# A change to a kernel

A Trainium2 kernel in Tile for eight cores. Each change is traced through the code before it is run; then its result is given, and at the end why.

## The inputs

From the reference program:

~~~python
kernel_name = 'mk_conv_preact_d1_conv_nhwc16_r2_6c1e6b'
_drawn_inputs = setup_float32
def setup_float32(seed: int=0):
    np.random.seed(seed)
    _w = jnp.asarray
    def _rec_inputs():
        import jax
        import jax.numpy as jnp
        _gk = jax.random.key(0)
        x = -0.0002928 + 1 * jax.random.normal(jax.random.fold_in(_gk, 1), (8, 256, 32, 16), jnp.float32)
        return x
    x = _rec_inputs()
    def _L0_conv_setup():
        import jax, jax.numpy as jnp
        import numpy as np
        B, S, C_IN, M = (8, 256, 32, 16)
        C_OUT, N_HEADS = (32, 8)
        C_H = C_OUT * N_HEADS
        def _mv_linear(x, W, b):
            return jnp.einsum('oc,bscm->bsom', W, x) + b[None, None, :, None]
        key = jax.random.key(0)
        ks = jax.random.split(key, 9)
        scale = 0.02
        return {'x': jax.random.normal(ks[0], (B, S, C_IN, M), dtype=jnp.float32), 'Wq': jax.random.normal(ks[1], (C_H, C_IN), dtype=jnp.float32) * scale, 'bq': jnp.zeros((C_H,), dtype=jnp.float32), 'Wk': jax.random.normal(ks[2], (C_H, C_IN), dtype=jnp.float32) * scale, 'bk': jnp.zeros((C_H,), dtype=jnp.float32), 'Wv': jax.random.normal(ks[3], (C_H, C_IN), dtype=jnp.float32) * scale, 'bv': jnp.zeros((C_H,), dtype=jnp.float32), 'Wo': jax.random.normal(ks[4], (C_OUT, C_H), dtype=jnp.float32) * scale, 'bo': jnp.zeros((C_OUT,), dtype=jnp.float32)}
    _L0_conv_all = _L0_conv_setup()
    _L0_conv_in = {k: v for k, v in _L0_conv_all.items() if k in ('Wq', 'bq', 'Wk', 'bk', 'Wv', 'bv', 'Wo', 'bo')}
    del _L0_conv_all
    return {'x': x, 'L0_conv_Wq': _L0_conv_in['Wq'], 'L0_conv_bq': _L0_conv_in['bq'], 'L0_conv_Wk': _L0_conv_in['Wk'], 'L0_conv_bk': _L0_conv_in['bk'], 'L0_conv_Wv': _L0_conv_in['Wv'], 'L0_conv_bv': _L0_conv_in['bv'], 'L0_conv_Wo': _L0_conv_in['Wo'], 'L0_conv_bo': _L0_conv_in['bo']}
def setup_float32(seed=0):
    import zlib
    import numpy as np
    out = dict(_drawn_inputs(seed))
    spreads = {'L0_conv_bq': (0.0, 0.388),
     'L0_conv_bk': (0.0, 0.338),
     'L0_conv_bv': (0.0, 0.1),
     'L0_conv_bo': (0.0, 0.1)}
    factors = {'L0_conv_Wq': 8.0, 'L0_conv_Wk': 3.111}
    for name, (base, spread) in spreads.items():
        noise = np.random.default_rng([zlib.crc32(name.encode()), seed]).standard_normal(out[name].shape)
        drawn = base * np.exp(spread * noise) if base else spread * noise
        out[name] = jnp.asarray(drawn.astype(out[name].dtype))
    for name, factor in factors.items():
        out[name] = (out[name] * factor).astype(out[name].dtype)
    return out
def setup_inputs():
    return {k: jnp.asarray(v).astype(jnp.bfloat16) for k, v in setup_float32(0).items()}
~~~

## The kernel

This version passes the check below.

~~~python
import concourse.bass as bass
import concourse.tile as tile
from concourse import mybir
from concourse.masks import make_identity
BF = mybir.dt.bfloat16
F32 = mybir.dt.float32
I32 = mybir.dt.int32
ALU = mybir.AluOpType
ACT = mybir.ActivationFunctionType
AX = mybir.AxisListType
def input_shard_spec():
    return {"x": (None, None, None, ("core_a", "core_b", "hbm"))}
def kernel(tc, ins, outs):
    nc = tc.nc
    x, out = ins["x"], outs[0]
    Wq, Wk, Wv, Wo = (ins["L0_conv_W" + k] for k in "qkvo")
    bq, bk, bv, bo = (ins["L0_conv_b" + k] for k in "qkvo")
    NB, G = 8, 4
    with (
        tc.sbuf_pool(name="const", bufs=1) as cp,
        tc.sbuf_pool(name="work", bufs=2) as wp,
        tc.psum_pool(name="pqk", bufs=2) as pqk,
        tc.psum_pool(name="pg", bufs=1) as ppg,
        tc.psum_pool(name="pt", bufs=1) as ppt,
        tc.psum_pool(name="pc", bufs=2) as ppc,
    ):
        x_sb = cp.tile([128, NB, 2, 64], BF, name="x_sb")
        xv = x.rearrange("b (p s) c m -> p b (s c m)", p=128)
        x_dst = x_sb[:].rearrange("p b s f -> p b (s f)")
        nc.sync.dma_start(out=x_dst[:, 0:2], in_=xv[:, 0:2])
        nc.sync.dma_start(out=x_dst[:, 2:8], in_=xv[:, 2:8])
        wq_in = cp.tile([128, 2, 32], BF, name="wq_in")
        wk_in = cp.tile([128, 2, 32], BF, name="wk_in")
        wv_in = cp.tile([128, 2, 32], BF, name="wv_in")
        wo_in = cp.tile([32, 256], BF, name="wo_in")
        b_in = cp.tile([128, 3, 2], BF, name="b_in")
        bo_in = cp.tile([1, 32], BF, name="bo_in")
        nc.scalar.dma_start(out=wk_in[:], in_=Wk.rearrange("(p h) c -> p h c", h=2))
        nc.gpsimd.dma_start(out=wq_in[:], in_=Wq.rearrange("(p h) c -> p h c", h=2))
        nc.scalar.dma_start(out=b_in[:, 0], in_=bk.rearrange("(p h) -> p h", h=2))
        nc.gpsimd.dma_start(out=b_in[:, 1], in_=bq.rearrange("(p h) -> p h", h=2))
        nc.sync.dma_start(out=wv_in[:], in_=Wv.rearrange("(p h) c -> p h c", h=2))
        nc.sync.dma_start(out=wo_in[:], in_=Wo[:, :])
        nc.sync.dma_start(out=b_in[:, 2], in_=bv.rearrange("(p h) -> p h", h=2))
        nc.sync.dma_start(out=bo_in[:], in_=bo[None, :])
        ident = cp.tile([128, 128], BF, name="ident")
        make_identity(nc, ident[:])
        avg = cp.tile([128, 128], F32, name="avg")
        nc.vector.memset(avg[:], 1.0 / 256.0)
        par = cp.tile([66, 66], I32, name="par")
        nc.gpsimd.iota(par[:], pattern=[[1, 66]], base=0, channel_multiplier=1)
        par2 = cp.tile([66, 66], I32, name="par2")
        nc.vector.tensor_scalar(par2[:], par[:], 1, None, op0=ALU.bitwise_and)
        mask = cp.tile([66, 66], F32, name="mask")
        nc.vector.tensor_scalar(mask[:], par2[:], -1.0, 1.0, op0=ALU.mult, op1=ALU.add)
        sel = cp.tile([1, 66], BF, name="sel")
        nc.vector.memset(sel[:], 0.0)
        nc.vector.memset(sel[:, 64:66], 1.0)
        xn = cp.tile([128, NB, 2, 66], BF, name="xn")
        nc.vector.memset(xn[:, :, :, 64:66], 1.0)
        bo4 = cp.tile([1, 4, 32], BF, name="bo4")
        nc.gpsimd.tensor_copy(out=bo4[:], in_=bo_in[:].unsqueeze(1).to_broadcast([1, 4, 32]))
        def dup(w_in, bias, name):
            w2 = cp.tile([128, 2, 66], BF, name=name)
            for h in range(2):
                nc.gpsimd.tensor_copy(
                    out=w2[:, h, 0:64].rearrange("p (c m) -> p c m", m=2),
                    in_=w_in[:, h].unsqueeze(2).to_broadcast([128, 32, 2]),
                )
            nc.gpsimd.tensor_copy(
                out=w2[:, :, 64:66], in_=bias.unsqueeze(2).to_broadcast([128, 2, 2])
            )
            return w2
        wk2 = dup(wk_in, b_in[:, 0], "wk2")
        wq2 = dup(wq_in, b_in[:, 1], "wq2")
        wv2 = dup(wv_in, b_in[:, 2], "wv2")
        wkT = cp.tile([66, 256], BF, name="wkT")
        ps = ppc.tile([66, 256], BF, name="pc")
        for h in range(2):
            nc.tensor.transpose(ps[:, h * 128 : (h + 1) * 128], wk2[:, h, :], ident[:])
        nc.scalar.copy(out=wkT[:], in_=ps[:])
        wqT = cp.tile([66, 2, 256], BF, name="wqT")
        ps = ppc.tile([66, 256], BF, name="pc")
        for h in range(2):
            nc.tensor.transpose(ps[:, h * 128 : (h + 1) * 128], wq2[:, h, :], ident[:])
        for m in range(2):
            nc.scalar.activation(out=wqT[:, m], in_=ps[:], func=ACT.Copy, scale=mask[:, m : m + 1])
        woT = cp.tile([128, 2, 32], BF, name="woT")
        ps = ppc.tile([128, 2, 32], BF, name="pc")
        wo_v = wo_in[:].rearrange("o (p h) -> o h p", h=2)
        for h in range(2):
            nc.tensor.transpose(ps[:, h], wo_v[:, h], ident[0:32, 0:32])
        nc.scalar.copy(out=woT[:], in_=ps[:])
        scale = cp.tile([128, NB], F32, name="scale")
        shift = cp.tile([128, NB], F32, name="shift")
        for lo, hi in ((0, 2), (2, 8)):
            n = hi - lo
            st = cp.tile([128, n, 2, 3], F32, name=f"st{lo}")
            for b in range(lo, hi):
                nc.vector.bn_stats(
                    out=st[:, b - lo].rearrange("p e k -> p (e k)"),
                    in_=x_sb[:, b].rearrange("p s f -> p (s f)"),
                )
            mt = cp.tile([128, 2, 2, n], F32, name=f"mt{lo}")
            mean = st[:, :, :, 1].rearrange("p b e -> p e b")
            m2 = st[:, :, :, 2].rearrange("p b e -> p e b")
            sq = cp.tile([128, 2, n], F32, name=f"sq{lo}")
            nc.vector.tensor_copy(out=mt[:, :, 0], in_=mean)
            nc.vector.tensor_tensor(out=sq[:], in0=mt[:, :, 0], in1=mt[:, :, 0], op=ALU.mult)
            nc.vector.scalar_tensor_tensor(
                out=mt[:, :, 1], in0=m2, scalar=1.0 / 64.0, in1=sq[:], op0=ALU.mult, op1=ALU.add
            )
            pst = ppg.tile([128, 2, n], F32, name="pg")
            for e in range(2):
                nc.tensor.matmul(pst[:], avg[:], mt[:, e], start=(e == 0), stop=(e == 1))
            ms = cp.tile([128, 2, n], F32, name=f"ms{lo}")
            nc.vector.tensor_copy(out=ms[:], in_=pst[:])
            msq = cp.tile([128, n], F32, name=f"msq{lo}")
            nc.vector.tensor_tensor(out=msq[:], in0=ms[:, 0], in1=ms[:, 0], op=ALU.mult)
            var = cp.tile([128, n], F32, name=f"var{lo}")
            nc.vector.tensor_tensor(out=var[:], in0=ms[:, 1], in1=msq[:], op=ALU.subtract)
            vare = cp.tile([128, n], F32, name=f"vare{lo}")
            nc.vector.tensor_scalar(vare[:], var[:], 0.0, 1e-5, op0=ALU.max, op1=ALU.add)
            lnv = cp.tile([128, n], F32, name=f"lnv{lo}")
            nc.scalar.activation(out=lnv[:], in_=vare[:], func=ACT.Ln)
            nc.scalar.activation(out=scale[:, lo:hi], in_=lnv[:], func=ACT.Exp, scale=-0.5)
            nc.vector.scalar_tensor_tensor(
                out=shift[:, lo:hi], in0=ms[:, 0], scalar=-1.0, in1=scale[:, lo:hi],
                op0=ALU.mult, op1=ALU.mult,
            )
            for b in range(lo, hi):
                eng = nc.vector if b < 2 else nc.gpsimd
                eng.tensor_scalar(
                    xn[:, b, :, 0:64], x_sb[:, b], scale[:, b : b + 1], shift[:, b : b + 1],
                    op0=ALU.mult, op1=ALU.add,
                )
        y_all = cp.tile([128, G, 8, 256], BF, name="y_all")
        yo = cp.tile([128, G, 4, 32, 8, 2], BF, name="yo")
        with tc.collective(replica_groups=[list(range(8))], shared_outs=[y_all[:]], sems=G) as cc:
            for g in range(G):
                pg = ppg.tile([66, 2, 66], F32, name="pg")
                for i in range(2):
                    for s in range(2):
                        a = xn[:, 2 * g + i, s, :]
                        nc.tensor.matmul(pg[:, i], a, a, start=(s == 0), stop=(s == 1))
                gm = wp.tile([66, 2, 66], BF, name="gm")
                nc.vector.tensor_tensor(
                    out=gm[:], in0=pg[:], in1=mask[:].unsqueeze(1).to_broadcast([66, 2, 66]), op=ALU.mult
                )
                pt = ppt.tile([66, 2, 256], F32, name="pt")
                for i in range(2):
                    nc.tensor.matmul(pt[:, i], gm[:, i], wkT[:], start=True, stop=True)
                t_sb = wp.tile([66, 2, 256], BF, name="t_sb")
                nc.scalar.copy(out=t_sb[:], in_=pt[:])
                ptx = ppt.tile([66, 2, 2, 128], BF, name="pt")
                for i in range(2):
                    for s in range(2):
                        nc.tensor.transpose(ptx[:, i, s], xn[:, 2 * g + i, s, :], ident[:])
                xnT = wp.tile([66, 2, 2, 128], BF, name="xnT")
                nc.vector.tensor_copy(out=xnT[:], in_=ptx[:])
                pc = ppc.tile([128, 512], F32, name="pc")
                cs = pc[:, 0:8].rearrange("p (b m k) -> p b m k", b=2, m=2)
                wf = pc[0:66, 16:144]
                fin = pc[:, 144:400].rearrange("p (b s f) -> p b s f", b=2, s=2)
                for i in range(2):
                    qk = pqk.tile([128, 4, 256], F32, name="qk")
                    for m in range(2):
                        for h in range(2):
                            nc.tensor.matmul(
                                qk[:, 2 * m + h], wqT[:, m, h * 128 : (h + 1) * 128], t_sb[:, i],
                                start=True, stop=True,
                            )
                    nm = wp.tile([128, 4], F32, name="nm")
                    nc.vector.tensor_reduce(out=nm[:], in_=qk[:], axis=AX.X, op=ALU.max, negate=True)
                    e = wp.tile([128, 4, 256], BF, name="e")
                    rs = wp.tile([128, 4], F32, name="rs")
                    for j in range(4):
                        nc.scalar.activation(
                            out=e[:, j], in_=qk[:, j], func=ACT.Exp, bias=nm[:, j : j + 1],
                            accum_out=rs[:, j : j + 1],
                        )
                    r32 = wp.tile([128, 4], F32, name="r32")
                    nc.vector.reciprocal(out=r32[:], in_=rs[:])
                    r = wp.tile([128, 4], BF, name="r")
                    nc.gpsimd.tensor_copy(out=r[:], in_=r32[:])
                    for m in range(2):
                        for k in range(2):
                            for h in range(2):
                                j = 2 * m + h
                                nc.tensor.matmul(
                                    cs[:, i, m, k : k + 1], e[:, j, k * 128 : (k + 1) * 128], r[:, j : j + 1],
                                    start=(h == 0), stop=(h == 1),
                                )
                wos = wp.tile([128, 4, 2, 32], BF, name="wos")
                nc.vector.tensor_tensor(
                    out=wos[:],
                    in0=woT[:].unsqueeze(1).to_broadcast([128, 4, 2, 32]),
                    in1=cs.rearrange("p b m k -> p (b m) k").unsqueeze(3).to_broadcast([128, 4, 2, 32]),
                    op=ALU.mult,
                )
                wfv = wf.rearrange("p (a o) -> p a o", o=32)
                for k in range(2):
                    nc.tensor.matmul(wfv, wv2[:, k, :], wos[:, :, k, :], start=(k == 0), stop=False)
                nc.tensor.matmul(wfv, sel[:], bo4[:], start=False, stop=True)
                wb = wp.tile([66, 2, 32, 2], BF, name="wb")
                nc.vector.tensor_tensor(
                    out=wb[:].rearrange("p b o m -> p b m o"),
                    in0=wf.rearrange("p (b m o) -> p b m o", b=2, m=2),
                    in1=mask[:, 0:2].unsqueeze(1).unsqueeze(3).to_broadcast([66, 2, 2, 32]),
                    op=ALU.mult,
                )
                for i in range(2):
                    for s in range(2):
                        nc.tensor.matmul(
                            fin[:, i, s], xnT[:, i, s], wb[:, i].rearrange("p o m -> p (o m)"),
                            start=True, stop=True,
                        )
                y = wp.tile([128, 2, 2, 64], BF, name="y", bufs=G)
                nc.vector.tensor_tensor(out=y[:], in0=fin, in1=x_sb[:, 2 * g : 2 * g + 2], op=ALU.add)
                cc.remote_dma_broadcast_einops(
                    y_all[:, g], y[:].rearrange("p b s f -> p (b s f)"), remote_sem=cc.sems[g],
                    repeat="R p f -> S p R f",
                )
                cc.wait_inc(cc.sems[g], 16, acquire=[y_all[:, g]])
                src = y_all[:, g].bitcast(F32).rearrange("p r (q c) -> p q c r", q=4)
                dst = yo[:, g].rearrange("p q c r m -> p q (c r m)").bitcast(F32).rearrange(
                    "p q (c r) -> p q c r", r=8)
                for q in range(4):
                    eng = nc.gpsimd if (g < 3 or q == 0) else nc.vector
                    eng.tensor_copy(out=dst[:, q], in_=src[:, q])
                nc.sync.dma_start(
                    out=out[2 * g : 2 * g + 2].rearrange("b (p s) c m -> p b (s c m)", p=128),
                    in_=yo[:, g].rearrange("p (b s) c r m -> p b (s c r m)", b=2),
                )
~~~

## The check

Each version is built for the chip and then run in the instruction-level simulator with its race detector on. The run must end, and the outputs must be finite and agree with the reference within bounds. A version can fail by a data race, a semaphore race, a deadlock, NaN or inf, wrong values, a read of memory that it has not written, or a refusal by the build. The simulator fills memory that was never written with NaN and refuses most reads of bytes that still belong to an earlier tile. Tile gives a tile its slot at its first write; tiles of one tag take their slots in the order in which the code first writes them, while other ready work may be reordered; a deadlock over slots is found when the kernel is built. The race detector takes semaphore waits and drains, with what follows from them, as order. Queue order serves between TensorE's matmuls and transposes, except in the row-tile case below; on another engine it does not order a compute instruction's write after an earlier compute instruction's read, whatever the distance. It also counts as data races, when nothing orders them, two engines on one PSUM bank and 32-partition quadrant, reads included; two matmuls from different row tiles of one tiling mode into one bank and quadrant; and two Pool instructions in which different Q7 cores both read or both write the same 16 partitions, the cores being counted from each operand's start partition. A wait on an engine's compute instruction covers its earlier compute instructions. Most reads of SBUF or PSUM bytes last written under another tensor's name are refused, padding included.

## Change 1, to the kernel above

~~~diff
--- before.py
+++ after.py
@@ -8,6 +8,8 @@
 ALU = mybir.AluOpType
 ACT = mybir.ActivationFunctionType
 AX = mybir.AxisListType
+ENG = mybir.EngineType
+EPS = 1e-5
 def input_shard_spec():
     return {"x": (None, None, None, ("core_a", "core_b", "hbm"))}
 def kernel(tc, ins, outs):
@@ -15,53 +17,101 @@
     x, out = ins["x"], outs[0]
     Wq, Wk, Wv, Wo = (ins["L0_conv_W" + k] for k in "qkvo")
     bq, bk, bv, bo = (ins["L0_conv_b" + k] for k in "qkvo")
-    NB, G = 8, 4
+    NB = 8
+    groups = [(0, 2), (2, 4), (4, 6), (6, 7), (7, 8)]
+    group_of = {b: gi for gi, (lo, hi) in enumerate(groups) for b in range(lo, hi)}
     with (
         tc.sbuf_pool(name="const", bufs=1) as cp,
         tc.sbuf_pool(name="work", bufs=2) as wp,
-        tc.psum_pool(name="pqk", bufs=2) as pqk,
+        tc.psum_pool(name="pqk", bufs=4) as pqk,
         tc.psum_pool(name="pg", bufs=1) as ppg,
         tc.psum_pool(name="pt", bufs=1) as ppt,
         tc.psum_pool(name="pc", bufs=2) as ppc,
+        tc.manual_schedule(engines={ENG.PE, ENG.Activation, ENG.DVE, ENG.Pool, ENG.SP}),
     ):
         x_sb = cp.tile([128, NB, 2, 64], BF, name="x_sb")
         xv = x.rearrange("b (p s) c m -> p b (s c m)", p=128)
         x_dst = x_sb[:].rearrange("p b s f -> p b (s f)")
-        nc.sync.dma_start(out=x_dst[:, 0:2], in_=xv[:, 0:2])
-        nc.sync.dma_start(out=x_dst[:, 2:8], in_=xv[:, 2:8])
         wq_in = cp.tile([128, 2, 32], BF, name="wq_in")
         wk_in = cp.tile([128, 2, 32], BF, name="wk_in")
         wv_in = cp.tile([128, 2, 32], BF, name="wv_in")
         wo_in = cp.tile([32, 256], BF, name="wo_in")
-        b_in = cp.tile([128, 3, 2], BF, name="b_in")
-        bo_in = cp.tile([1, 32], BF, name="bo_in")
-        nc.scalar.dma_start(out=wk_in[:], in_=Wk.rearrange("(p h) c -> p h c", h=2))
-        nc.gpsimd.dma_start(out=wq_in[:], in_=Wq.rearrange("(p h) c -> p h c", h=2))
-        nc.scalar.dma_start(out=b_in[:, 0], in_=bk.rearrange("(p h) -> p h", h=2))
-        nc.gpsimd.dma_start(out=b_in[:, 1], in_=bq.rearrange("(p h) -> p h", h=2))
-        nc.sync.dma_start(out=wv_in[:], in_=Wv.rearrange("(p h) c -> p h c", h=2))
+        bq_in = cp.tile([128, 2], BF, name="bq_in")
+        bk_in = cp.tile([128, 2], BF, name="bk_in")
+        bv_in = cp.tile([128, 2], BF, name="bv_in")
+        bo4 = cp.tile([1, 4, 32], BF, name="bo4")
+        wview = lambda w: w.rearrange("(p h) c -> p h c", h=2)
+        bview = lambda v: v.rearrange("(p h) -> p h", h=2)
+        nc.sync.dma_start(out=x_dst[:, 0:2], in_=xv[:, 0:2])
+        nc.scalar.dma_start(out=wk_in[:], in_=wview(Wk))
+        nc.sync.dma_start(out=x_dst[:, 2:8], in_=xv[:, 2:8])
+        nc.scalar.dma_start(out=bk_in[:], in_=bview(bk))
+        nc.sync.dma_start(out=wq_in[:], in_=wview(Wq))
+        nc.sync.dma_start(out=bq_in[:], in_=bview(bq))
+        nc.sync.dma_start(out=wv_in[:], in_=wview(Wv))
         nc.sync.dma_start(out=wo_in[:], in_=Wo[:, :])
-        nc.sync.dma_start(out=b_in[:, 2], in_=bv.rearrange("(p h) -> p h", h=2))
-        nc.sync.dma_start(out=bo_in[:], in_=bo[None, :])
+        nc.sync.dma_start(out=bv_in[:], in_=bview(bv))
+        nc.sync.dma_start(out=bo4[:], in_=bo[None, None, :].to_broadcast([1, 4, 32]))
+        par = cp.tile([66, 66], I32, name="par")
+        nc.gpsimd.iota(par[:], pattern=[[1, 66]], base=0, channel_multiplier=1)
         ident = cp.tile([128, 128], BF, name="ident")
         make_identity(nc, ident[:])
         avg = cp.tile([128, 128], F32, name="avg")
-        nc.vector.memset(avg[:], 1.0 / 256.0)
-        par = cp.tile([66, 66], I32, name="par")
-        nc.gpsimd.iota(par[:], pattern=[[1, 66]], base=0, channel_multiplier=1)
+        nc.vector.memset(avg[:], 1.0 / 16384.0)
+        xc = cp.tile([128, NB, 2, 66], BF, name="xc")
+        nc.vector.memset(xc[:, :, :, 64:66], 1.0)
         par2 = cp.tile([66, 66], I32, name="par2")
         nc.vector.tensor_scalar(par2[:], par[:], 1, None, op0=ALU.bitwise_and)
+        sel = cp.tile([1, 66], BF, name="sel")
+        nc.vector.memset(sel[:], 0.0)
         mask = cp.tile([66, 66], F32, name="mask")
         nc.vector.tensor_scalar(mask[:], par2[:], -1.0, 1.0, op0=ALU.mult, op1=ALU.add)
-        sel = cp.tile([1, 66], BF, name="sel")
-        nc.vector.memset(sel[:], 0.0)
         nc.vector.memset(sel[:, 64:66], 1.0)
-        xn = cp.tile([128, NB, 2, 66], BF, name="xn")
-        nc.vector.memset(xn[:, :, :, 64:66], 1.0)
-        bo4 = cp.tile([1, 4, 32], BF, name="bo4")
-        nc.gpsimd.tensor_copy(out=bo4[:], in_=bo_in[:].unsqueeze(1).to_broadcast([1, 4, 32]))
-        def dup(w_in, bias, name):
-            w2 = cp.tile([128, 2, 66], BF, name=name)
+        mhalf = cp.tile([128, NB], F32, name="mhalf")
+        nc.vector.memset(mhalf[:], -0.5)
+        av = cp.tile([66, 2], F32, name="av")
+        nc.vector.memset(av[64:66], 1.0)
+        am0 = cp.tile([66, 2, 66], F32, name="am0")
+        nc.vector.tensor_copy(
+            out=am0[:, :, 64:66], in_=mask[:, 64:66].unsqueeze(1).to_broadcast([66, 2, 2])
+        )
+        am = cp.tile([66, NB, 66], F32, name="am")
+        junk = cp.tile([128, 128], BF, name="junk")
+        sums = {}
+        def stats_sums(lo, hi):
+            n = hi - lo
+            st = cp.tile([128, 2, n], F32, name=f"st{lo}")
+            sums[lo] = st
+            for b in range(lo, hi):
+                nc.scalar.activation(
+                    out=junk[:], in_=x_sb[:, b].rearrange("p s f -> p (s f)"), func=ACT.Square,
+                    accum_out=st[:, 1, b - lo : b - lo + 1],
+                )
+            nc.vector.tensor_reduce(
+                out=st[:, 0], in_=x_sb[:, lo:hi].rearrange("p b s f -> p b (s f)"), axis=AX.X, op=ALU.add
+            )
+        rstd = cp.tile([128, NB], F32, name="rstd")
+        def stats_pe(lo, hi):
+            n = hi - lo
+            ps = ppg.tile([128, 2, n], F32, name="pg")
+            nc.tensor.matmul(ps[:], avg[:], sums[lo][:], start=True, stop=True)
+            return ps
+        def var_of(ms, lo, hi):
+            n = hi - lo
+            msq = cp.tile([128, n], F32, name=f"msq{lo}")
+            for b in range(n):
+                nc.vector.tensor_scalar(
+                    msq[:, b : b + 1], ms[:, 0, b : b + 1], ms[:, 0, b : b + 1], EPS,
+                    op0=ALU.mult, op1=ALU.subtract,
+                )
+            v = cp.tile([128, n], F32, name=f"v{lo}")
+            for b in range(n):
+                nc.vector.tensor_scalar(
+                    v[:, b : b + 1], ms[:, 1, b : b + 1], msq[:, b : b + 1], EPS,
+                    op0=ALU.subtract, op1=ALU.max,
+                )
+            return v
+        def dup(w_in, bias, w2):
             for h in range(2):
                 nc.gpsimd.tensor_copy(
                     out=w2[:, h, 0:64].rearrange("p (c m) -> p c m", m=2),
@@ -70,165 +120,254 @@
             nc.gpsimd.tensor_copy(
                 out=w2[:, :, 64:66], in_=bias.unsqueeze(2).to_broadcast([128, 2, 2])
             )
-            return w2
-        wk2 = dup(wk_in, b_in[:, 0], "wk2")
-        wq2 = dup(wq_in, b_in[:, 1], "wq2")
-        wv2 = dup(wv_in, b_in[:, 2], "wv2")
+        wk2 = cp.tile([128, 2, 66], BF, name="wk2")
+        wq2 = cp.tile([128, 2, 66], BF, name="wq2")
+        wv2 = cp.tile([128, 2, 66], BF, name="wv2")
         wkT = cp.tile([66, 256], BF, name="wkT")
+        wqT = cp.tile([66, 2, 256], BF, name="wqT")
+        woT = cp.tile([128, 2, 32], BF, name="woT")
+        stats_sums(0, 2)
+        dup(wk_in, bk_in[:], wk2)
+        ms0 = stats_pe(0, 2)
         ps = ppc.tile([66, 256], BF, name="pc")
         for h in range(2):
             nc.tensor.transpose(ps[:, h * 128 : (h + 1) * 128], wk2[:, h, :], ident[:])
         nc.scalar.copy(out=wkT[:], in_=ps[:])
-        wqT = cp.tile([66, 2, 256], BF, name="wqT")
+        v0 = var_of(ms0, 0, 2)
+        nc.gpsimd.tensor_tensor(out=rstd[:, 0:2], in0=v0[:], in1=mhalf[:, 0:2], op=ALU.pow)
+        for b in range(2):
+            nc.vector.tensor_scalar(
+                xc[:, b, :, 0:64], x_sb[:, b], ms0[:, 0, b : b + 1], None, op0=ALU.subtract
+            )
+        dup(wq_in, bq_in[:], wq2)
         ps = ppc.tile([66, 256], BF, name="pc")
         for h in range(2):
             nc.tensor.transpose(ps[:, h * 128 : (h + 1) * 128], wq2[:, h, :], ident[:])
         for m in range(2):
             nc.scalar.activation(out=wqT[:, m], in_=ps[:], func=ACT.Copy, scale=mask[:, m : m + 1])
-        woT = cp.tile([128, 2, 32], BF, name="woT")
-        ps = ppc.tile([128, 2, 32], BF, name="pc")
-        wo_v = wo_in[:].rearrange("o (p h) -> o h p", h=2)
-        for h in range(2):
-            nc.tensor.transpose(ps[:, h], wo_v[:, h], ident[0:32, 0:32])
-        nc.scalar.copy(out=woT[:], in_=ps[:])
-        scale = cp.tile([128, NB], F32, name="scale")
-        shift = cp.tile([128, NB], F32, name="shift")
-        for lo, hi in ((0, 2), (2, 8)):
-            n = hi - lo
-            st = cp.tile([128, n, 2, 3], F32, name=f"st{lo}")
+        t_sbs, xcTs, pgs = {}, {}, {}
+        def gram(b0):
+            pg = ppg.tile([66, 2, 66], F32, name="pg")
+            for i in range(2):
+                for s in range(2):
+                    a = xc[:, b0 + i, s, :]
+                    nc.tensor.matmul(pg[:, i], a, a, start=(s == 0), stop=(s == 1))
+            pgs[b0] = pg
+        def t_stage(b0, evac):
+            gm = wp.tile([66, 2, 66], BF, name="gm")
+            pg = pgs[b0]
+            if b0 == 0:
+                for i in range(2):
+                    nc.vector.scalar_tensor_tensor(
+                        out=gm[:, i], in0=pg[:, i], scalar=av[:, i : i + 1], in1=am0[:, i],
+                        op0=ALU.mult, op1=ALU.mult,
+                    )
+            else:
+                nc.vector.tensor_tensor(out=gm[:], in0=pg[:], in1=am[:, b0 : b0 + 2], op=ALU.mult)
+            pt = ppt.tile([66, 2, 256], F32, name="pt")
+            for i in range(2):
+                nc.tensor.matmul(pt[:, i], gm[:, i], wkT[:], start=True, stop=True)
+            t_sb = wp.tile([66, 2, 256], BF, name="t_sb", bufs=3)
+            evac(out=t_sb[:], in_=pt[:])
+            for i in range(2):
+                t_sbs[b0 + i] = t_sb[:, i]
+        def xcT_stage(b0, evac):
+            ptx = ppt.tile([66, 2, 2, 128], BF, name="pt")
+            for i in range(2):
+                for s in range(2):
+                    nc.tensor.transpose(ptx[:, i, s], xc[:, b0 + i, s, :], ident[:])
+            xcT = wp.tile([66, 2, 2, 128], BF, name="xcT", bufs=4)
+            evac(out=xcT[:], in_=ptx[:])
+            for i in range(2):
+                xcTs[b0 + i] = xcT[:, i]
+        def scale_masks(lo, hi):
             for b in range(lo, hi):
-                nc.vector.bn_stats(
-                    out=st[:, b - lo].rearrange("p e k -> p (e k)"),
-                    in_=x_sb[:, b].rearrange("p s f -> p (s f)"),
-                )
-            mt = cp.tile([128, 2, 2, n], F32, name=f"mt{lo}")
-            mean = st[:, :, :, 1].rearrange("p b e -> p e b")
-            m2 = st[:, :, :, 2].rearrange("p b e -> p e b")
-            sq = cp.tile([128, 2, n], F32, name=f"sq{lo}")
-            nc.vector.tensor_copy(out=mt[:, :, 0], in_=mean)
-            nc.vector.tensor_tensor(out=sq[:], in0=mt[:, :, 0], in1=mt[:, :, 0], op=ALU.mult)
-            nc.vector.scalar_tensor_tensor(
-                out=mt[:, :, 1], in0=m2, scalar=1.0 / 64.0, in1=sq[:], op0=ALU.mult, op1=ALU.add
-            )
-            pst = ppg.tile([128, 2, n], F32, name="pg")
-            for e in range(2):
-                nc.tensor.matmul(pst[:], avg[:], mt[:, e], start=(e == 0), stop=(e == 1))
-            ms = cp.tile([128, 2, n], F32, name=f"ms{lo}")
-            nc.vector.tensor_copy(out=ms[:], in_=pst[:])
-            msq = cp.tile([128, n], F32, name=f"msq{lo}")
-            nc.vector.tensor_tensor(out=msq[:], in0=ms[:, 0], in1=ms[:, 0], op=ALU.mult)
-            var = cp.tile([128, n], F32, name=f"var{lo}")
-            nc.vector.tensor_tensor(out=var[:], in0=ms[:, 1], in1=msq[:], op=ALU.subtract)
-            vare = cp.tile([128, n], F32, name=f"vare{lo}")
-            nc.vector.tensor_scalar(vare[:], var[:], 0.0, 1e-5, op0=ALU.max, op1=ALU.add)
-            lnv = cp.tile([128, n], F32, name=f"lnv{lo}")
-            nc.scalar.activation(out=lnv[:], in_=vare[:], func=ACT.Ln)
-            nc.scalar.activation(out=scale[:, lo:hi], in_=lnv[:], func=ACT.Exp, scale=-0.5)
-            nc.vector.scalar_tensor_tensor(
-                out=shift[:, lo:hi], in0=ms[:, 0], scalar=-1.0, in1=scale[:, lo:hi],
-                op0=ALU.mult, op1=ALU.mult,
-            )
-            for b in range(lo, hi):
-                eng = nc.vector if b < 2 else nc.gpsimd
-                eng.tensor_scalar(
-                    xn[:, b, :, 0:64], x_sb[:, b], scale[:, b : b + 1], shift[:, b : b + 1],
-                    op0=ALU.mult, op1=ALU.add,
-                )
-        y_all = cp.tile([128, G, 8, 256], BF, name="y_all")
-        yo = cp.tile([128, G, 4, 32, 8, 2], BF, name="yo")
-        with tc.collective(replica_groups=[list(range(8))], shared_outs=[y_all[:]], sems=G) as cc:
-            for g in range(G):
-                pg = ppg.tile([66, 2, 66], F32, name="pg")
-                for i in range(2):
-                    for s in range(2):
-                        a = xn[:, 2 * g + i, s, :]
-                        nc.tensor.matmul(pg[:, i], a, a, start=(s == 0), stop=(s == 1))
-                gm = wp.tile([66, 2, 66], BF, name="gm")
-                nc.vector.tensor_tensor(
-                    out=gm[:], in0=pg[:], in1=mask[:].unsqueeze(1).to_broadcast([66, 2, 66]), op=ALU.mult
-                )
-                pt = ppt.tile([66, 2, 256], F32, name="pt")
-                for i in range(2):
-                    nc.tensor.matmul(pt[:, i], gm[:, i], wkT[:], start=True, stop=True)
-                t_sb = wp.tile([66, 2, 256], BF, name="t_sb")
-                nc.scalar.copy(out=t_sb[:], in_=pt[:])
-                ptx = ppt.tile([66, 2, 2, 128], BF, name="pt")
-                for i in range(2):
-                    for s in range(2):
-                        nc.tensor.transpose(ptx[:, i, s], xn[:, 2 * g + i, s, :], ident[:])
-                xnT = wp.tile([66, 2, 2, 128], BF, name="xnT")
-                nc.vector.tensor_copy(out=xnT[:], in_=ptx[:])
-                pc = ppc.tile([128, 512], F32, name="pc")
-                cs = pc[:, 0:8].rearrange("p (b m k) -> p b m k", b=2, m=2)
-                wf = pc[0:66, 16:144]
-                fin = pc[:, 144:400].rearrange("p (b s f) -> p b s f", b=2, s=2)
-                for i in range(2):
-                    qk = pqk.tile([128, 4, 256], F32, name="qk")
-                    for m in range(2):
-                        for h in range(2):
-                            nc.tensor.matmul(
-                                qk[:, 2 * m + h], wqT[:, m, h * 128 : (h + 1) * 128], t_sb[:, i],
-                                start=True, stop=True,
-                            )
-                    nm = wp.tile([128, 4], F32, name="nm")
-                    nc.vector.tensor_reduce(out=nm[:], in_=qk[:], axis=AX.X, op=ALU.max, negate=True)
-                    e = wp.tile([128, 4, 256], BF, name="e")
-                    rs = wp.tile([128, 4], F32, name="rs")
-                    for j in range(4):
-                        nc.scalar.activation(
-                            out=e[:, j], in_=qk[:, j], func=ACT.Exp, bias=nm[:, j : j + 1],
-                            accum_out=rs[:, j : j + 1],
+                a = rstd[0:66, b : b + 1]
+                nc.gpsimd.tensor_scalar(am[:, b, 0:64], mask[:, 0:64], a, None, op0=ALU.mult)
+                nc.gpsimd.tensor_copy(out=am[64:66, b, 64:66], in_=mask[64:66, 64:66])
+                nc.gpsimd.tensor_scalar(am[0:64, b, 64:66], mask[0:64, 64:66], a[0:64], None, op0=ALU.mult)
+                nc.gpsimd.tensor_scalar(am[0:64, b, 0:64], am[0:64, b, 0:64], a[0:64], None, op0=ALU.mult)
+        qks, nms, es, rss = {}, {}, {}, {}
+        def qk_stage(u):
+            b, m = divmod(u, 2)
+            qk = pqk.tile([128, 2, 256], F32, name="qk")
+            for h in range(2):
+                nc.tensor.matmul(
+                    qk[:, h], wqT[:, m, h * 128 : (h + 1) * 128], t_sbs[b], start=True, stop=True
+                )
+            qks[u] = qk
+        def max_stage(u):
+            nm = wp.tile([128, 2], F32, name="nm", bufs=4)
+            nc.vector.tensor_reduce(out=nm[:], in_=qks[u][:], axis=AX.X, op=ALU.max, negate=True)
+            nms[u] = nm
+        def exp_stage(u):
+            b, m = divmod(u, 2)
+            if m == 0:
+                es[b] = wp.tile([128, 4, 256], BF, name="e", bufs=3)
+                rss[b] = wp.tile([128, 4], F32, name="rs", bufs=3)
+            for h in range(2):
+                j = 2 * m + h
+                nc.scalar.activation(
+                    out=es[b][:, j], in_=qks[u][:, h], func=ACT.Exp, bias=nms[u][:, h : h + 1],
+                    accum_out=rss[b][:, j : j + 1],
+                )
+        y_all = [
+            cp.tile([128, 8, (hi - lo) * 128], BF, name=f"y_all{gi}") for gi, (lo, hi) in enumerate(groups)
+        ]
+        pcs, woss, wbs, ys = {}, {}, {}, {}
+        def cs_of(gi):
+            n = groups[gi][1] - groups[gi][0]
+            return pcs[gi][:, 0 : 4 * n].rearrange("p (b m k) -> p b m k", b=n, m=2)
+        def colsum_stage(b):
+            gi = group_of[b]
+            lo, hi = groups[gi]
+            if b == lo:
+                pcs[gi] = ppc.tile([128, 512], F32, name="pc")
+            r = wp.tile([128, 4], BF, name="r")
+            with nc.allow_low_precision("softmax weights feed a bf16 matmul"):
+                nc.vector.reciprocal(out=r[:], in_=rss[b][:])
+            cs = cs_of(gi)
+            for m in range(2):
+                for k in range(2):
+                    for h in range(2):
+                        j = 2 * m + h
+                        nc.tensor.matmul(
+                            cs[:, b - lo, m, k : k + 1], es[b][:, j, k * 128 : (k + 1) * 128], r[:, j : j + 1],
+                            start=(h == 0), stop=(h == 1),
                         )
-                    r32 = wp.tile([128, 4], F32, name="r32")
-                    nc.vector.reciprocal(out=r32[:], in_=rs[:])
-                    r = wp.tile([128, 4], BF, name="r")
-                    nc.gpsimd.tensor_copy(out=r[:], in_=r32[:])
-                    for m in range(2):
-                        for k in range(2):
-                            for h in range(2):
-                                j = 2 * m + h
-                                nc.tensor.matmul(
-                                    cs[:, i, m, k : k + 1], e[:, j, k * 128 : (k + 1) * 128], r[:, j : j + 1],
-                                    start=(h == 0), stop=(h == 1),
-                                )
-                wos = wp.tile([128, 4, 2, 32], BF, name="wos")
-                nc.vector.tensor_tensor(
-                    out=wos[:],
-                    in0=woT[:].unsqueeze(1).to_broadcast([128, 4, 2, 32]),
-                    in1=cs.rearrange("p b m k -> p (b m) k").unsqueeze(3).to_broadcast([128, 4, 2, 32]),
-                    op=ALU.mult,
-                )
-                wfv = wf.rearrange("p (a o) -> p a o", o=32)
-                for k in range(2):
-                    nc.tensor.matmul(wfv, wv2[:, k, :], wos[:, :, k, :], start=(k == 0), stop=False)
-                nc.tensor.matmul(wfv, sel[:], bo4[:], start=False, stop=True)
-                wb = wp.tile([66, 2, 32, 2], BF, name="wb")
-                nc.vector.tensor_tensor(
-                    out=wb[:].rearrange("p b o m -> p b m o"),
-                    in0=wf.rearrange("p (b m o) -> p b m o", b=2, m=2),
-                    in1=mask[:, 0:2].unsqueeze(1).unsqueeze(3).to_broadcast([66, 2, 2, 32]),
-                    op=ALU.mult,
-                )
-                for i in range(2):
-                    for s in range(2):
-                        nc.tensor.matmul(
-                            fin[:, i, s], xnT[:, i, s], wb[:, i].rearrange("p o m -> p (o m)"),
-                            start=True, stop=True,
-                        )
-                y = wp.tile([128, 2, 2, 64], BF, name="y", bufs=G)
-                nc.vector.tensor_tensor(out=y[:], in0=fin, in1=x_sb[:, 2 * g : 2 * g + 2], op=ALU.add)
-                cc.remote_dma_broadcast_einops(
-                    y_all[:, g], y[:].rearrange("p b s f -> p (b s f)"), remote_sem=cc.sems[g],
-                    repeat="R p f -> S p R f",
-                )
-                cc.wait_inc(cc.sems[g], 16, acquire=[y_all[:, g]])
-                src = y_all[:, g].bitcast(F32).rearrange("p r (q c) -> p q c r", q=4)
-                dst = yo[:, g].rearrange("p q c r m -> p q (c r m)").bitcast(F32).rearrange(
-                    "p q (c r) -> p q c r", r=8)
-                for q in range(4):
-                    eng = nc.gpsimd if (g < 3 or q == 0) else nc.vector
-                    eng.tensor_copy(out=dst[:, q], in_=src[:, q])
-                nc.sync.dma_start(
-                    out=out[2 * g : 2 * g + 2].rearrange("b (p s) c m -> p b (s c m)", p=128),
-                    in_=yo[:, g].rearrange("p (b s) c r m -> p b (s c r m)", b=2),
-                )
+        def wos_stage(gi):
+            n = groups[gi][1] - groups[gi][0]
+            wos = wp.tile([128, 2 * n, 2, 32], BF, name="wos")
+            nc.vector.tensor_tensor(
+                out=wos[:],
+                in0=woT[:].unsqueeze(1).to_broadcast([128, 2 * n, 2, 32]),
+                in1=cs_of(gi).rearrange("p b m k -> p (b m) k").unsqueeze(3).to_broadcast([128, 2 * n, 2, 32]),
+                op=ALU.mult,
+            )
+            wf = pcs[gi][0:66, 16 : 16 + 64 * n].rearrange("p (a o) -> p a o", o=32)
+            for k in range(2):
+                nc.tensor.matmul(wf, wv2[:, k, :], wos[:, :, k, :], start=(k == 0), stop=False)
+            nc.tensor.matmul(
+                wf, sel[:], bo4[:, 0 : 2 * n], start=False, stop=True
+            )
+        def wb_stage(gi):
+            lo, hi = groups[gi]
+            n = hi - lo
+            wb = wp.tile([66, n, 32, 2], BF, name="wb")
+            nc.vector.tensor_tensor(
+                out=wb[:].rearrange("p b o m -> p b m o"),
+                in0=pcs[gi][0:66, 16 : 16 + 64 * n].rearrange("p (b m o) -> p b m o", b=n, m=2),
+                in1=am[:, lo:hi, 64:66].unsqueeze(3).to_broadcast([66, n, 2, 32]),
+                op=ALU.mult,
+            )
+            fin = pcs[gi][:, 144 : 144 + 128 * n].rearrange("p (b s f) -> p b s f", b=n, s=2)
+            for i in range(n):
+                for s in range(2):
+                    nc.tensor.matmul(
+                        fin[:, i, s], xcTs[lo + i][:, s], wb[:, i].rearrange("p o m -> p (o m)"),
+                        start=True, stop=True,
+                    )
+        def y_stage(gi):
+            lo, hi = groups[gi]
+            n = hi - lo
+            y = wp.tile([128, n, 2, 64], BF, name=f"y{gi}", bufs=1)
+            fin = pcs[gi][:, 144 : 144 + 128 * n].rearrange("p (b s f) -> p b s f", b=n, s=2)
+            nc.vector.tensor_tensor(out=y[:], in0=fin, in1=x_sb[:, lo:hi], op=ALU.add)
+            ys[gi] = y
+        def send(gi):
+            cc.remote_dma_broadcast_einops(
+                y_all[gi][:], ys[gi][:].rearrange("p b s f -> p (b s f)"), remote_sem=cc.sems[gi],
+                repeat="R p f -> S p R f",
+            )
+            cc.wait_inc(cc.sems[gi], 16, acquire=[y_all[gi][:]])
+        def store(gi, eng_of):
+            lo, hi = groups[gi]
+            n = 2 * (hi - lo)
+            yo = cp.tile([128, n, 32, 8, 2], BF, name=f"yo{gi}")
+            src = y_all[gi][:].bitcast(F32).rearrange("p r (q c) -> p q c r", q=n)
+            dst = yo[:].rearrange("p q c r m -> p q (c r m)").bitcast(F32).rearrange(
+                "p q (c r) -> p q c r", r=8
+            )
+            for q in range(n):
+                eng_of(q).tensor_copy(out=dst[:, q], in_=src[:, q])
+            nc.sync.dma_start(
+                out=out[lo:hi].rearrange("b (p s) c m -> p b (s c m)", p=128),
+                in_=yo[:].rearrange("p (b s) c r m -> p b (s c r m)", s=2),
+            )
+        with tc.collective(
+            replica_groups=[list(range(8))], shared_outs=[t[:] for t in y_all], sems=len(groups)
+        ) as cc:
+            gram(0)
+            nc.vector.tensor_copy(out=av[0:64], in_=rstd[0:64, 0:2])
+            for i in range(2):
+                nc.vector.tensor_scalar(
+                    am0[:, i, 0:64], mask[:, 0:64], rstd[0:66, i : i + 1], None, op0=ALU.mult
+                )
+            t_stage(0, nc.vector.tensor_copy)
+            stats_sums(2, 8)
+            for u in range(4):
+                qk_stage(u)
+            ms2p = stats_pe(2, 8)
+            max_stage(0)
+            ms2 = cp.tile([128, 2, 6], F32, name="ms2")
+            nc.vector.tensor_copy(out=ms2[:], in_=ms2p[:])
+            v2 = var_of(ms2, 2, 8)
+            max_stage(1)
+            exp_stage(0)
+            for b in range(2, 4):
+                nc.gpsimd.tensor_scalar(
+                    xc[:, b, :, 0:64], x_sb[:, b], ms2[:, 0, b - 2 : b - 1], None, op0=ALU.subtract
+                )
+            nc.gpsimd.tensor_tensor(out=rstd[:, 2:8], in0=v2[:], in1=mhalf[:, 2:8], op=ALU.pow)
+            scale_masks(2, 4)
+            gram(2)
+            xcT_stage(0, nc.vector.tensor_copy)
+            scale_masks(0, 2)
+            dup(wv_in, bv_in[:], wv2)
+            ps = ppc.tile([128, 2, 32], BF, name="pc")
+            wo_v = wo_in[:].rearrange("o (p h) -> o h p", h=2)
+            for h in range(2):
+                nc.tensor.transpose(ps[:, h], wo_v[:, h], ident[0:32, 0:32])
+            nc.vector.tensor_copy(out=woT[:], in_=ps[:])
+            for b in range(4, 8):
+                nc.gpsimd.tensor_scalar(
+                    xc[:, b, :, 0:64], x_sb[:, b], ms2[:, 0, b - 2 : b - 1], None, op0=ALU.subtract
+                )
+            scale_masks(4, 8)
+            def done(b, k):
+                gi = group_of[b]
+                if groups[gi][1] != b + 1:
+                    return
+                (wos_stage, wb_stage, y_stage, send)[k](gi)
+            for u in range(1, 16):
+                exp_stage(u)
+                if u + 1 < 16:
+                    max_stage(u + 1)
+                b, m = divmod(u, 2)
+                if m == 0 and b > 0:
+                    colsum_stage(b - 1)
+                if b % 2 == 0:
+                    if m == 1 and b + 2 < 8:
+                        t_stage(b + 2, nc.scalar.copy)
+                        if b + 4 < 8:
+                            gram(b + 4)
+                    if m == 0:
+                        xcT_stage(b, nc.vector.tensor_copy)
+                if u + 3 < 16:
+                    qk_stage(u + 3)
+                if m == 1 and b > 0:
+                    done(b - 1, 0)
+                    done(b - 1, 1)
+                if m == 0 and b > 1:
+                    done(b - 2, 2)
+                    done(b - 2, 3)
+                if m == 1 and b > 3 and group_of[b - 4] < 2 and groups[group_of[b - 4]][1] == b - 3:
+                    store(group_of[b - 4], lambda q: nc.gpsimd)
+            colsum_stage(7)
+            for k in range(2, 4):
+                done(6, k)
+            for k in range(4):
+                done(7, k)
+            store(2, lambda q: nc.gpsimd)
+            store(3, lambda q: (nc.gpsimd, nc.vector)[q])
+            store(4, lambda q: nc.vector)
~~~

### Trace

1. The hunks, in order.
   - Constants `ENG` and `EPS`. `groups` becomes five ranges, two of them single-batch.
   - `pqk` goes from 2 tiles of two banks to 4 tiles of one bank, and `tc.manual_schedule` covers all five engines.
   - Loads are reordered. The biases become three tiles, `bo4` is loaded by a broadcast DMA, and `avg` becomes 1/16384.
   - `xn` becomes `xc` (centred only). New tiles are `mhalf`, `av`, `am0`, `am`, `junk`, `rstd`.
   - Statistics use ScalarE Square with `accum_out` plus a VectorE sum; rstd is a Pool `pow`.
   - The group loop becomes stage functions over units u = 0..15, with tags pg, pt, pc, qk, t_sb, xcT, e, rs, nm.
   - `y_all`, `yo` and the semaphores are per group.

2. PSUM space. `qk` [128,2,256] F32 is 2048 bytes, so 4 banks. `pg` takes 1, `pt` 1 (2x256x4 = 2048), `pc` 2. The total is 8, which is exactly what a partition has.

3. Are the statistics the same? Per partition 128 elements are summed and 128 partitions are averaged, and 128x128 = 16384. The old form averaged 2x128 means with 1/256. `msq = m*m - EPS`, then `max(E2 - msq, EPS)`, gives variance plus EPS, and `pow` with -0.5 gives rstd. In `var_of`, `ms0` is in PSUM with a PSUM pointer scalar. The Trainium skill's PSUM page limits VectorE to one PSUM tensor input and says that pointer scalars do not count.

4. Is the folding right? The Gram matrix needs a*a on 64x64, a on the cross blocks and 1 on the corner.
   - Batches 0 and 1: `av` is a on rows 0..63 and 1 on 64..65. `am0` is mask*a in columns 0..63 and mask in 64..65. The products are a*a, a, a, 1.
   - Later batches: `am` gets mask*a on 66 rows, mask on the corner, mask*a on the side, then one more factor a on rows 0..63. The result is the same.
   - `wb_stage` uses columns 64..65 of `am`: a on data rows, 1 on the ones rows. With `xcT` this restores xn.

5. Slots under a fixed order.
   - qk: units 0..3 precede the loop. At u=1 `qk_stage(4)` needs unit 0 released; `max_stage(0)` and `exp_stage(0)` are already issued. At u=12 `qk_stage(15)` needs unit 11, whose exp comes at u=11.
   - pg: ms0, gram 0, stats(2,8), gram 2, gram 4 (u=1, after `t_stage(2)`), gram 6 (u=5, after `t_stage(4)`). Each reader precedes the next first write.
   - pc: wk, wq, wo, then groups 0..4. Group 2 starts at u=10 (`colsum_stage(4)`) in group 0's slot, freed by `y_stage(0)` at u=6. Group 3 starts at u=14 and group 1's y is at u=10. Group 4 starts after the loop and group 2's y is at u=14.
   - t_sb, 3 slots: the fourth is at u=9, and the units of batches 0 and 1 were multiplied before the loop. `e`, 3 slots: batch 3 at u=6, while `colsum_stage(0)` is at u=2. No slot cycle is found.

6. Data order. `t_stage(2)` at u=1 sets `t_sbs[2]` before `qk_stage(4)` reads it. `xcT_stage(2)` runs at u=4 and is read by `wb_stage(1)` at u=9 (`done(3, 1)`, b=4, m=1). `store(0)` at u=11 follows `send(0)` at u=6, and `store(1)` at u=15 follows `send(1)` at u=10. Every core sends in the same order, so no cycle across cores appears. The engine that carries `wait_inc` is not printed.

7. First reads. `am0` columns 64..65 come from the copy, 0..63 from the loop. `av` rows 64..65 come from a memset, 0..63 from rstd. All four blocks of `am` are written for b = 0..7. The two one-batch groups use `wf` columns 16..79 and `fin` 144..271, inside 512. Each accumulation in a bank finishes before the next `start`, because TensorE keeps program order.

8. Pool instructions with start partitions other than 0. In `scale_masks`, for each b:
   - A: `am[:, b, 0:64]` from `mask[:, 0:64]`, start 0, 66 partitions. Partitions 64 and 65 go to core 4.
   - B: `tensor_copy(out=am[64:66, b, 64:66], in_=mask[64:66, 64:66])`, start 64, 2 partitions. Counted from the operand's start, the core is 0.
   
   Both read `mask` in partitions 64..79 and both write `am` there, A by core 4 and B by core 0. Is there a wait between them?

9. The bytes differ: A writes columns 0..63, B columns 64..65. There is no RAW, WAR or WAW overlap between them, and two reads of `mask` create no dependency. `mask` comes from VectorE long before. A itself waits for `rstd`, but that wait precedes A. Nothing printed makes B wait for A's completion. The GPSIMD page of the Trainium skill says consecutive Pool instructions are no barrier between Q7 cores: one core may start the next instruction while others still finish the previous one. Core 0 can therefore reach B while core 4 is in A.

10. Could a neighbour close it? C and D cover rows 0..63, so cores 0..3 on partitions 0..63; D depends on A, but both come after B. A of the next b then meets the preceding B in the same way: D's wait on A covers A and what came before it, not B. The 128-partition Pool subtracts of `xc` use core 4 on partitions 64..79 too. The original code had only Pool operands starting at 0, so this pairing is new. The first instance is `scale_masks(2, 4)`, b = 2.

11. The remaining places. `av[64:66]` and its memset are on VectorE, where the Q7 rule does not apply. `dup`, `store` and the iota start at partition 0. `reciprocal` into BF is inside `allow_low_precision`. In the `nc.vector` stage operands, SBUF inputs of one instruction start in the same quadrant.

12. Weighing. Values, slots and banks hold up. An open pair is A against B in `scale_masks`, with different Q7 cores on one 16-partition block, both reading and both writing, and no byte overlap from which an ordering wait would arise. It is there for every b on every schedule, since the Pool order is fixed. The forecast is a data race on the Pool engine. The remaining doubt is whether an ordering wait is added for reasons the lines do not show.

Verdict before the run: it fails with a data race (chance of passing: 23 in 100).

### Result

The version passed the check.

## Why change 1 passed

A near version was refused by the build:

~~~text
AssertionError: matmul output must be fp32 out.dtype=bfloat16
~~~

From that version to this one:

~~~diff
--- before.py
+++ after.py
@@ -40,5 +40,5 @@
         bk_in = cp.tile([128, 2], BF, name="bk_in")
         bv_in = cp.tile([128, 2], BF, name="bv_in")
-        bo4 = cp.tile([1, 2, 2, 32], BF, name="bo4")
+        bo4 = cp.tile([1, 4, 32], BF, name="bo4")
         wview = lambda w: w.rearrange("(p h) c -> p h c", h=2)
         bview = lambda v: v.rearrange("(p h) -> p h", h=2)
@@ -52,5 +52,5 @@
         nc.sync.dma_start(out=wo_in[:], in_=Wo[:, :])
         nc.sync.dma_start(out=bv_in[:], in_=bview(bv))
-        nc.sync.dma_start(out=bo4[:], in_=bo[None, None, None, :].to_broadcast([1, 2, 2, 32]))
+        nc.sync.dma_start(out=bo4[:], in_=bo[None, None, :].to_broadcast([1, 4, 32]))
         par = cp.tile([66, 66], I32, name="par")
         nc.gpsimd.iota(par[:], pattern=[[1, 66]], base=0, channel_multiplier=1)
@@ -165,5 +165,5 @@
             else:
                 nc.vector.tensor_tensor(out=gm[:], in0=pg[:], in1=am[:, b0 : b0 + 2], op=ALU.mult)
-            pt = ppt.tile([66, 2, 256], BF, name="pt")
+            pt = ppt.tile([66, 2, 256], F32, name="pt")
             for i in range(2):
                 nc.tensor.matmul(pt[:, i], gm[:, i], wkT[:], start=True, stop=True)
@@ -249,5 +249,5 @@
                 nc.tensor.matmul(wf, wv2[:, k, :], wos[:, :, k, :], start=(k == 0), stop=False)
             nc.tensor.matmul(
-                wf, sel[:], bo4[:, 0:n].rearrange("p b m o -> p (b m) o"), start=False, stop=True
+                wf, sel[:], bo4[:, 0 : 2 * n], start=False, stop=True
             )
         def wb_stage(gi):
@@ -347,11 +347,11 @@
                 if m == 0 and b > 0:
                     colsum_stage(b - 1)
-                if b % 2 == 0 and b + 2 < 8:
-                    if m == 1:
+                if b % 2 == 0:
+                    if m == 1 and b + 2 < 8:
                         t_stage(b + 2, nc.scalar.copy)
                         if b + 4 < 8:
                             gram(b + 4)
-                    else:
-                        xcT_stage(b + 2, nc.vector.tensor_copy)
+                    if m == 0:
+                        xcT_stage(b, nc.vector.tensor_copy)
                 if u + 3 < 16:
                     qk_stage(u + 3)
~~~

The tightest place is PSUM and its output types. `qk` in four one-bank slots, `pg` and `pt` in one each and `pc` in two fill all eight banks. The `pt` tag serves both matmuls and transposes. `pt = ppt.tile([66, 2, 256], F32, name="pt")` receives `nc.tensor.matmul(pt[:, i], gm[:, i], wkT[:], ...)`. The near version gave this tile `BF` and was refused with "matmul output must be fp32". The PSUM skill page states the same rule for trn2 and excepts transposes, which is why `ptx` may stay `BF`.

The near version also called `xcT_stage(b + 2, ...)` at m = 0. Since the loop starts at u = 1, batch 2 would get no entry before `wb_stage(1)` reads it at u = 9; the build stopped earlier, so this is not run. `xcT_stage(b, ...)` now makes the pairs that start at batches 2, 4 and 6 at u = 4, 8 and 12, in time for u = 9, 13 and 15.

The Pool pair in `scale_masks`, core 4 against core 0 on partitions 64 and 65, is a kind the check counts. The pass shows that it was not reported, so likely Tile, which generates all semaphores, ordered it; no printed wait proves this.

The trace in hindsight. The forecast was wrong. Step 9 went wrong in its last sentence, "Core 0 can therefore reach B while core 4 is in A"; that nothing printed makes B wait is true of the lines, but it does not carry that conclusion. Its facts about the cores are right: A, `am[:, b, 0:64]`, reaches partitions 64 and 65 with core 4, and B, `am[64:66, b, 64:66]`, with core 0. It assumed without checking that Tile places waits only where bytes overlap. The kernel writes no semaphore by hand for any local dependency, and Tile's stated contract is that it generates every one, so the absence of a written wait was no evidence of a missing one. The hazard itself is real on trn2; it is the lack of order that was not established. Step 12 repeated the error by forecasting a data race from that pair, although it named an unseen ordering wait as the remaining doubt.

The slot and order counts in steps 2, 5 and 6 hold on recount. Step 6 rightly placed `xcT_stage(2)` at u = 4, ahead of its reader at u = 9. It wrongly presupposed that an engine carries `wait_inc`: by default that call only declares the count, and this core's later accesses of the acquired `y_all` tile wait for it. The dtype of `pt`, where the near version was at fault, was counted for space in step 2 but never checked as a matmul output type.

To carry over. In a Tile kernel, when a Pool operand starting at partition 64 meets one starting at 0, identify the differing Q7 cores, but do not infer a missing wait from disjoint bytes alone. When a PSUM tag is shared by matmuls and transposes, check each tile's dtype against the instruction that writes it.
